# A change to a kernel

A Trainium2 kernel in raw Bass. Each change is traced through the code before it is run; then its result is given, and at the end why.

## The inputs

The reference program's inputs, by name, type and shape:

~~~text
x: float32 [6250, 256]
src: int32 [100000]
dst: int32 [100000]
edge_attr_20: float32 [100000, 20]
L0_gnn_Wf1: float32 [20, 256]
L0_gnn_bf1: float32 [256]
L0_gnn_Wf2: float32 [256, 256]
L0_gnn_bf2: float32 [256]
L0_gnn_Wu1: float32 [256, 256]
L0_gnn_bu1: float32 [256]
L0_gnn_Wu2: float32 [256, 256]
L0_gnn_bu2: float32 [256]
L0_gnn_gamma: float32 [256]
L0_gnn_beta: float32 [256]
L0_mix_Wqkv: float32 [256, 768]
L0_mix_Wproj: float32 [256, 256]
L0_mix_bproj: float32 [256]
L0_mix_ln_g: float32 [256]
L0_mix_ln_b: float32 [256]
L0_mix_Wg1: float32 [256, 64]
L0_mix_bg1: float32 [64]
L0_mix_Wg2: float32 [64, 256]
L0_mix_bg2: float32 [256]
L0_ffn_W_fx: float32 [256, 512]
L0_ffn_b_fx: float32 [512]
L0_ffn_W_x: float32 [256, 512]
L0_ffn_b_x: float32 [512]
L0_ffn_W_slice: float32 [64, 64]
L0_ffn_b_slice: float32 [64]
L0_ffn_W_q: float32 [64, 64]
L0_ffn_W_k: float32 [64, 64]
L0_ffn_W_v: float32 [64, 64]
L0_ffn_W_out: float32 [512, 256]
L0_ffn_b_out: float32 [256]
L0_ffn_temperature: float32 [1, 8, 1, 1]
~~~

## The kernel

This version passes the check below. Parts that the changes do not touch are left out, as marked.

~~~python
from contextlib import ExitStack
import concourse.bass as bass
from concourse import mybir
from concourse.alu_op_type import AluOpType as ALU
F32 = mybir.dt.float32
F32R = mybir.dt.float32r
I32 = mybir.dt.int32
ACT = mybir.ActivationFunctionType
X = mybir.AxisListType.X
ds = bass.ds
P = 128
NODES, C = 6250, 256
CB = C // P
NT = -(-NODES // P)
TAIL = NODES - (NT - 1) * P
NPAD = NT * P
GT = 7
NG = NT // GT
GC = GT * P
HC = GC // 2
EDGES, EF = 100000, 20
ET = 8
EC = ET * P
NCH = 2 * -(-EDGES // (2 * EC))
EPAD = NCH * EC
TRASH = NODES
PAD_SRC = NODES + P
# ... lines 28 to 33 stand in the diff
HG = FH * FG
HGB = HG // P
EPS = 1e-5
BIAS_ROWS = 33
XW = C + 2
def tail_cols(s, h):
    return max(0, min(HC, NODES - (NG - 1) * GC - h * HC))
# ... lines 41 to 52 left out
def combine_moments(nc, dve, m, t0, n, step, base):
    half = lambda k: m.raw[:, ds(t0, n), k]
    cut = lambda b: b[:, ds(t0, n)]
    s, d, q = (m.tmp[:, k, ds(t0, n)] for k in range(3))
    nc.vector.tensor_tensor(s, half(1), half(4), ALU.add).then_inc(step, 1)
    nc.vector.tensor_tensor(d, half(1), half(4), ALU.subtract).then_inc(step, 1)
    nc.vector.tensor_tensor(q, half(2), half(5), ALU.add).then_inc(step, 1)
    dve.wait_ge(step, base + 3)
# ... lines 61 to 63 left out
    nc.vector.tensor_scalar(q, q, 1.0 / C, EPS, ALU.mult, ALU.add).then_inc(step, 1)
    dve.wait_ge(step, base + 6)
    nc.vector.tensor_tensor(cut(m.rstd), q, d, ALU.add).then_inc(step, 1)
MOMENT_STEPS = 7
def clear_table(eng, g, k):
# ... lines 69 to 75 stand in the diff
    xn = sb("xn_a", [P, NT, C], F32)
    ones_f = sb("ones_f", [BIAS_ROWS, P], F32)
# ... lines 78 to 86 left out
    zero_ready = sem("a_zero_ready")
# ... lines 88 to 94 left out
    last = len(parts) - 1
    with nc.Block() as block:
        @block.sync
        def _(sp):
            for k, (t0, n) in enumerate(parts[:-1]):
                sp.dma_start(x[:, t0:t0 + n, :], split_rows(g.x_dram, t0, n)).then_inc(x_in[k], 16)
            sp.wait_ge(tail_clear, 1)
            sp.dma_start(x[0:TAIL, NT - 1, :], g.x_dram[(NT - 1) * P:NODES, :]).then_inc(x_in[last], 16)
            for k, (t0, n) in enumerate(parts):
                sp.wait_ge(xn_ready, t0 + n)
                sp.dma_start(split_rows(g.xn_dram, t0, n), xn[:, t0:t0 + n, :]).then_inc(xn_out, 16)
# ... lines 106 to 112 stand in the diff
            nc.gpsimd.affine_select(out=g.ident[:], in_=g.ident[:], compare_op=ALU.not_equal, fill=1.0,
                                    base=0, pattern=[[-1, P]], channel_multiplier=1)
            nc.gpsimd.affine_select(out=g.earlier[:], in_=g.earlier[:], compare_op=ALU.is_gt, fill=0.0,
                                    base=0, pattern=[[-1, P]], channel_multiplier=1)
            nc.gpsimd.iota(g.trash_i[:], pattern=[[0, 1]], base=TRASH, channel_multiplier=1)
        @block.scalar
        def _(act):
# ... lines 120 to 126 left out
            act.wait_ge(zero_ready, 1)
# ... lines 128 to 134 left out
        def _(dve):
# ... lines 136 to 141 left out
            def gather_stats(k):
# ... lines 143 to 149 left out
                dve.sem_inc(var_ready, 1)
            def normalise(k):
# ... lines 152 to 155 left out
                for t in range(t0, t0 + n):
                    nc.vector.tensor_scalar(xn[:, t, :], x[:, t, :], m.mean[:, t:t + 1],
                                            m.rstd[:, t:t + 1], ALU.subtract, ALU.mult).then_inc(xn_ready, 1)
# ... lines 159 to 217 left out
def is_first(v):
    return isinstance(v, int) and v == 0
def pair_tiles(k):
    return range(2 * k, min(2 * k + 2, GT))
def messages_and_attention(nc, sem, sb, g):
    HE = EC // 2
    PAIRS = ET // 2
# ... lines 225 to 230 left out
    src_row = sb("src_row", [P, 2, EC], I32)
    src_f = sb("src_f", [P, NCH * ET], F32)
# ... lines 233 to 249 stand in the diff
    cols_in = sem("e_cols_in")
    cols_ready = sem("e_cols_ready")
# ... lines 252 to 258 left out
    hid_made = sem("e_hid_made")
    hid_ready = sem("e_hid_ready")
# ... lines 261 to 266 stand in the diff
    out_ready = sem("e_out_ready")
    sum_made = sem("e_sum_made")
    sum_ready = sem("e_sum_ready")
    added = [sem(f"e_added{k}") for k in range(TABLES)]
    passed = sem("e_passed")
# ... lines 272 to 283 stand in the diff
    t_made, t_free = sem("m_t_made"), sem("m_t_free")
    k_made, k_free = sem("m_k_made"), sem("m_k_free")
# ... lines 286 to 294 left out
    stage = sem("m_stage")
# ... lines 296 to 300 left out
    def along(eng, chunk, scores=None, gram=None, context=None, output=None):
# ... lines 302 to 315 left out
        with eng.Fori(3 * PAIRS_PER_PASS, NCH // 2 - 1) as i:
            chunk(i, 0, False, lambda q: None)
            chunk(i, 1, False, lambda q: None)
        chunk(NCH // 2 - 1, 0, False, lambda q: None)
        chunk(NCH // 2 - 1, 1, True, lambda q: None)
    with nc.Block() as block:
        @block.sync
# ... lines 323 to 330 stand in the diff
                    for copy in range(3):
                        sp.dma_start(attr[32 * copy:32 * copy + EF, h, :],
                                     g.attr_T[:, ds(c * EC + h * HE, HE)]).then_inc(attr_in[h], 16)
                if not is_first(i):
# ... lines 335 to 340 stand in the diff
                    sp.wait_ge(t_made, T_SCORES + 4 * s + 4)
                    sp.wait_ge(stats, GT * s + GT)
                    load_stage(0 if isinstance(s, int) and s == NG - 1 else s + 1)
            def gram(s, slot):
                if slot == 12:
                    sp.wait_ge(gram_made, 1 + GT * s + GT)
                    load_stage(0 if isinstance(s, int) and s == NG - 1 else s + 1)
# ... lines 348 to 358 left out
            def output(s, slot):
# ... lines 360 to 362 left out
                if slot == 12 and not (isinstance(s, int) and s == NG - 1):
                    sp.wait_ge(presum_ready, 4 * s + 4)
                    load_stage(s + 1)
            sp.dma_start(src_i, g.src_cols).then_inc(cols_in, 16)
            sp.dma_start(dst_all[:], g.dst_cols).then_inc(cols_in, 16)
            sp.wait_ge(cleared, 2)
            for copy in range(3):
                sp.dma_start(wf1_raw[32 * copy:32 * copy + EF, :], g.w["gnn_Wf1"]).then_inc(wf1_in, 16)
            load_stage(0)
            along(sp, chunk, scores, gram, lambda: load_x(0), output)
            store_res(NG - 1)
            sp.wait_ge(res_out, 16 * NG)
        @block.gpsimd
        def _(pool):
            def gather(i, p):
                c = 2 * i + p
                pool.wait_ge(idx_ready, c + 1)
# ... lines 380 to 396 stand in the diff
                    if t % 2 == 0:
                        pool.wait_ge(sum_ready, PAIRS * c + t // 2 + 1)
                    k = t % TABLES
                    if is_first(c) and t < TABLES:
                        pool.wait_ge(g.table_clear[k], 16 * CLEARS)
                    else:
                        pool.wait_ge(added[k], 16 * (PER * c + t // TABLES))
                    pool.sem_inc(passed, 1)
# ... lines 405 to 413 stand in the diff
        @block.tensor
        def _(pe):
            T = nc.tensor
# ... lines 417 to 424 left out
            def filt(i, p, j):
# ... lines 426 to 429 left out
                if not (is_first(c) and j < 2):
                    pe.wait_ge(msg_ready, PAIRS * c + j - 1)
                for t in range(2):
                    out = fps[j % 2][:, ds(t * C, C)]
                    T.matmul(out, g.ones2[:], g.bf2[:], start=True, stop=False)
                    for f in range(CB):
                        mm = T.matmul(out, hidT[:, h, f, ds((2 * (j % 2) + t) * P, P)], g.wf2[:, f, :],
                                      start=False, stop=f == CB - 1)
# ... lines 438 to 451 stand in the diff
                    merge(i + p - 1, 1 - p, 3)
                work(0)
                filt(i, p, 1)
                merge(i, p, 0)
                if not last:
                    hidden(i + p, 1 - p, 0)
                work(1)
# ... lines 459 to 464 stand in the diff
                    hidden(i + p, 1 - p, 1)
                work(3)
            def turn_rows(out, rows, n_tiles):
                for t in range(n_tiles):
                    for b in range(CB):
                        mm = T.transpose(out[:, ds((t * CB + b) * P, P)], rows[:, t, ds(b * P, P)], g.ident[:])
# ... lines 471 to 477 left out
            def scores(s, slot):
                if slot < 4:
# ... lines 480 to 483 left out
                    turn_rows(bankT, xn[:, tiles[0]:tiles[-1] + 1, :], len(tiles)).then_inc(t_made, 1)
# ... lines 485 to 519 left out
            def context():
                pe.wait_ge(stage, 1)
# ... lines 522 to 534 left out
            def output(s, slot):
                t0, k0 = T_OUT + T_OUT_PER * s, K_OUT + K_OUT_PER * s
                if 1 <= slot < 5:
# ... lines 538 to 540 left out
                    turn_rows(bankT, xhat[:, k % 2, :, :], len(pair_tiles(k))).then_inc(t_made, 1)
# ... lines 542 to 563 left out
                if slot >= 12:
# ... lines 565 to 567 left out
                    for n, t in enumerate(pair_tiles(k)):
                        out = bankK[:, ds(n * C, C)]
                        T.matmul(out, g.ones2[:], g.bproj[:], start=True, stop=False)
                        for f in range(CB):
                            mm = T.matmul(out, gate[:, f, ds(t * P, P)], g.wproj[:, f, :],
# ... lines 573 to 581 stand in the diff
        def _(act):
            A = nc.scalar
            def silu(i, p, h):
                c = 2 * i + p
                act.wait_ge(hid_made, 2 * c + h + 1)
                if not is_first(c):
                    act.wait_ge(filt_made, PAIRS * (c - 1) + 2 * h + 2)
                for f in range(CB):
                    A.activation(hidT[:, h, f, :], hps[f][:], ACT.Silu, bias=g.bf1[:, f:f + 1]).then_inc(hid_ready, 1)
            def copy_sums(i, p, j):
                c = 2 * i + p
                act.wait_ge(sum_made, PAIRS * c + j + 1)
                if not is_first(i):
                    for k in range(TABLES):
# ... lines 596 to 613 stand in the diff
                A.activation(dst[:, :, ds(c0, n * P)].rearrange("p f (t n) -> p f t n", n=P),
                             bankT[:, 0:n * C].rearrange("p (t f n) -> p f t n", f=CB, n=P),
                             ACT.Copy).then_inc(t_free, 1)
            def scores(s, slot):
                if slot < 4:
                    act.wait_ge(t_made, T_SCORES + 4 * s + slot + 1)
                    copy_turned(g.xT, s * GC + slot * 2 * P, len(pair_tiles(slot)))
                if isinstance(s, int) and s == NG - 1 and slot == 14:
                    act.wait_ge(var_ready, 1)
                    A.activation(m.rstd[:], m.rstd[:], ACT.Sqrt).then_inc(std_ready, 1)
# ... lines 624 to 633 left out
            def output(s, slot):
# ... lines 635 to 640 left out
                if 5 <= slot < 7:
                    h = slot - 5
                    act.wait_ge(k_made, k0 + h + 1)
                    A.activation(hid[:, ds(h * HC, HC)], bankK[0:GH, 0:HC], ACT.Gelu,
                                 bias=g.bg1f[:, 0:1]).then_inc(k_free, 1)
                if 7 <= slot < 11:
                    j = slot - 7
                    h, f = j // CB, j % CB
# ... lines 649 to 659 stand in the diff
        def _(dve):
            V = nc.vector
            def split_attr(i, p, h):
                c = 2 * i + p
                dve.wait_ge(attr_in[h], 48 * (c + 1))
                if not is_first(c):
                    dve.wait_ge(hid_made, 2 * (c - 1) + h + 1)
                V.tensor_copy(attr_parts[:, h, :], attr[:, h, :]).then_inc(attr_rounded, 1)
                dve.wait_ge(attr_rounded, 2 * c + h + 1)
# ... lines 669 to 675 stand in the diff
                    dve.wait_ge(row_in[p], 16 * i + 16)
                    if not is_first(i):
                        dve.wait_ge(sum_made, PAIRS * (c - 1))
                for t in range(2 * j, 2 * j + 2):
                    row = src_row[:, p, ds(t * P, P)]
                    col = src_f[:, ds(c * ET + t, 1)]
                    V.tensor_scalar(same[:, p, t, :], row, col, None, ALU.is_equal)
# ... lines 683 to 685 left out
            def out_rows(i, p):
                c = 2 * i + p
                dve.wait_ge(same_ready, PAIRS * c + PAIRS)
                V.scalar_tensor_tensor(out=redirect[:], in0=rank[:], scalar=0.0, in1=to_trash[:, ds(c * ET, ET)],
                                       op0=ALU.is_gt, op1=ALU.mult).then_inc(redirected, 1)
                dve.wait_ge(redirected, c + 1)
                if not is_first(i):
                    for k in range(TABLES):
                        dve.wait_ge(added[k], 16 * PER * (c - 1))
# ... lines 695 to 702 stand in the diff
                V.tensor_tensor(msg[:, j % 2, :, :], fps[j % 2][:].rearrange("p (t c) -> p t c", c=C),
                                gathered[p][:, ds(2 * j, 2), :], ALU.mult).then_inc(msg_ready, 1)
            def chunk(i, p, last, work):
                for j in range(PAIRS):
                    message(i, p, j)
                    if j % 2 == 0 and not last:
# ... lines 709 to 716 stand in the diff
            def scores(s, slot):
                if slot < 4:
# ... lines 719 to 722 left out
                if 5 <= slot < 9:
# ... lines 724 to 727 left out
                    V.tensor_reduce(g.k_max[:, f, ds(2 * s + h, 1)], bankK[:, 0:n], X, ALU.max).then_inc(k_free, 1)
# ... lines 729 to 735 left out
                if slot == 10:
                    dve.wait_ge(k_made, K_FOLD + 1)
                    V.tensor_tensor(g.bg1f[:], bankK[0:GH, 0:1], g.bg1[:], ALU.add).then_inc(k_free, 1)
# ... lines 739 to 746 left out
                if slot == 13:
# ... lines 748 to 750 left out
                    dve.sem_inc(var_ready, 1)
            def gram(s, slot):
                if is_first(s) and slot == 0:
                    dve.wait_ge(std_ready, 1)
                if 4 <= slot < 4 + GT:
# ... lines 756 to 759 left out
                    V.tensor_copy(e_node[0:rows, t % 2, :], bankT[0:rows, 0:C]).then_inc(node_ready, 1)
                    dve.wait_ge(node_ready, GT * s + t + 1)
                    dve.sem_inc(t_free, 1)
            def context():
# ... lines 764 to 770 stand in the diff
                V.reciprocal(g.k_inv[:], g.k_tot[:]).then_inc(stage, 1)
                dve.wait_ge(stage, 3)
                dve.wait_ge(folded, CB + 1 + P // MD)
                dve.wait_ge(k_made, K_CTX + 1)
                for f in range(CB):
                    V.scalar_tensor_tensor(out=ctx_m[:, f, :], in0=bankK[:, ds(f * P, P)],
                                           scalar=g.k_inv[:, f:f + 1], in1=g.head_mask[:],
                                           op0=ALU.mult, op1=ALU.mult).then_inc(stage, 1)
                dve.wait_ge(stage, 3 + CB)
                dve.sem_inc(k_free, 1)
                dve.wait_ge(t_made, T_CTX + 1)
                V.tensor_copy(g.wqm[:], bankT[:].rearrange("p (b n) -> p b n", b=CB)).then_inc(t_free, 1)
                dve.wait_ge(rstd_ready, 1)
            def output(s, slot):
# ... lines 785 to 794 left out
                if 4 <= slot < 8:
                    k = slot - 4
                    if k == 0:
                        dve.wait_ge(x_in, 16 * (s + 1) + (16 if isinstance(s, int) and s == NG - 1 else 0))
                    tiles = pair_tiles(k)
                    here = slice(tiles[0], tiles[-1] + 1)
                    V.tensor_tensor(res[:, here, :], res[:, here, :], xn[:, here, :], ALU.add).then_inc(presum_ready, 1)
                if 8 <= slot < 12:
# ... lines 803 to 807 left out
                    V.tensor_tensor(cols, bankT[:, 0:HC], cols, ALU.mult).then_inc(t_free, 1)
                if slot >= 12:
# ... lines 810 to 814 left out
                    V.tensor_tensor(res[:, here, :], bankK[:, 0:len(tiles) * C].rearrange("p (t c) -> p t c", c=C),
                                    res[:, here, :], ALU.add).then_inc(res_ready, 1)
                    dve.wait_ge(res_ready, 4 * s + k + 1)
                    dve.sem_inc(k_free, 1)
            dve.sem_inc(t_free, 1)
# ... lines 820 to 832 stand in the diff
            V.tensor_tensor(wf1_parts[32:64, :], wf1_raw[32:64, :], wf1_parts[32:64, :].bitcast(F32),
# ... lines 834 to 839 stand in the diff
            along(dve, chunk, scores, gram, context, output)
def update_nodes(nc, sem, sb, g):
# ... lines 842 to 849 left out
    spread = sb("slice_bias_rows", [BIAS_ROWS, HG], F32)
# ... lines 851 to 865 left out
    turned = sem("u_turned")
# ... lines 867 to 892 left out
    with nc.Block() as block:
        @block.sync
        def _(sp):
            for s in range(NG):
                if s >= 2:
                    sp.wait_ge(turned, 4 * (s - 1))
# ... lines 899 to 902 left out
        def _(pe):
            pe.wait_ge(weights_in, 16 * len(weights))
            for s in range(NG):
                pe.wait_ge(agg_ready, s + 1)
                for k in range(4):
# ... lines 908 to 913 left out
                    mm.then_inc(turned, 1)
# ... lines 915 to 950 left out
        def _(act):
# ... lines 952 to 961 left out
            for s in range(NG):
                for k in range(4):
                    n = 2 if k < 3 else 1
                    act.wait_ge(turned, 4 * s + k + 1)
                    if s:
                        act.wait_ge(hid_made, 4 * s)
                    nc.scalar.activation(
                        aggT[:, :, ds(k * 2 * P, n * P)].rearrange("p f (t n) -> p f t n", n=P),
                        turn[k % 2][:, 0:n * C].rearrange("p (t f n) -> p f t n", f=CB, n=P),
                        ACT.Copy).then_inc(turn_copied, 1)
# ... lines 972 to 989 left out
        def _(dve):
            def fold_slices():
                dve.wait_ge(fold, 5)
                dve.wait_ge(folded, 1)
                nc.vector.tensor_tensor(heads(bias[:]), heads(g.ps[2][0:1, :]),
                                        b_slice[:].unsqueeze(1).to_broadcast([1, FH, FG]), ALU.add).then_inc(fold, 1)
# ... lines 996 to 1006 left out
                nc.vector.tensor_copy(spread[:], g.ps[3][0:BIAS_ROWS, :]).then_inc(fold, 1)
                dve.wait_ge(fold, 8)
                nc.vector.tensor_copy(g.logit_bias[:], spread[:]).then_inc(fold, 1)
# ... lines 1010 to 1013 left out
            def gather_sums(s):
                dve.wait_ge(parts_in[s % 2], 32 * (s // 2 + 1))
                a, b = part[s % 2]
                nc.vector.tensor_tensor(a[:], a[:], b[:], ALU.add).then_inc(agg_ready, 1)
# ... lines 1018 to 1027 left out
            for s in range(NG):
                if s + 1 < NG:
                    gather_sums(s + 1)
                for j in range(4):
                    h, f = j // CB, j % CB
                    dve.wait_ge(h_made, 4 * s + j + 1)
                    nc.vector.tensor_scalar(hT[:, f, ds(s * GC + h * HC, HC)], hps[f][:, 0:HC],
                                            g.bu2[:, f:f + 1], None, ALU.add).then_inc(h_ready, 1)
                    dve.wait_ge(h_ready, 4 * s + j + 1)
                    n = HC if s < NG - 1 else tail_cols(s, h)
                    nc.vector.bn_stats(raw[:, f, 2 * s + h, :],
                                       hT[:, f, ds(s * GC + h * HC, n)]).then_inc(stats, 1)
# ... lines 1040 to 1043 left out
            nc.vector.tensor_scalar(sd[:], mv[:, :, 1], EPS, None, ALU.add).then_inc(chain, 1)
# ... lines 1045 to 1052 left out
            nc.vector.tensor_tensor(shift[:], g.beta[:], shift[:], ALU.subtract).then_inc(chain, 1)
# ... lines 1054 to 1068 left out
def slice_tokens(nc, sem, sb, g):
# ... lines 1070 to 1072 left out
    turned = sem("h_turned")
# ... lines 1074 to 1079 left out
    sum_ready = sem("h_sum_ready")
# ... lines 1081 to 1119 left out
    with nc.Block() as block:
# ... lines 1121 to 1173 left out
        def _(act):
            A = nc.scalar
# ... lines 1176 to 1224 left out
        def _(dve):
# ... lines 1226 to 1231 left out
            def low_xT(t, r):
                dve.wait_ge(xT_high, t + 1)
                V.tensor_tensor(xTl[r % 2][:], blocks(tps[:, 0:C]), xTh[r % 2][:].bitcast(F32),
                                ALU.subtract).then_inc(xT_low, 1)
            def shift(t, r):
                dve.wait_ge(logit_made, t + 1)
                V.tensor_reduce(neg_max[r % 2][:], heads(lps[r % 2][:]), X, ALU.max, negate=True).then_inc(max_ready, 1)
                dve.wait_ge(max_ready, t + 1)
                V.tensor_tensor(heads(ex[r][:]), heads(lps[r % 2][:]), wide(neg_max[r % 2][:]),
                                ALU.add).then_inc(shifted, 1)
            def divide(t, r):
                dve.wait_ge(exp_ready, t + 1)
                V.tensor_reduce(tot[r % 2][:], heads(ex[r][:]), X, ALU.add).then_inc(sum_ready, 1)
                dve.wait_ge(sum_ready, t + 1)
# ... lines 1246 to 1265 left out
def slice_attention(nc, sem, sb, g):
# ... lines 1267 to 1293 left out
    with nc.Block() as block:
# ... lines 1295 to 1302 left out
        def _(dve):
            V = nc.vector
            for q in range(HGB):
                V.tensor_scalar(norm[:, q, 0:1], acc[q][:, C:C + 1], EPS, None, ALU.add).then_inc(vec, 1)
# ... lines 1307 to 1322 left out
            V.tensor_reduce(neg[:], heads(g.ps[7][0:FG, :]), X, ALU.max, negate=True).then_inc(vec, 1)
            dve.wait_ge(vec, 17)
            V.tensor_tensor(heads(at[:]), heads(g.ps[7][0:FG, :]), wide(neg[:]), ALU.add).then_inc(vec, 1)
            dve.wait_ge(expo, 1)
            V.tensor_reduce(tot[:], heads(at[:]), X, ALU.add).then_inc(vec, 1)
# ... lines 1328 to 1339 left out
        def _(act):
            act.wait_ge(vec, 18)
            nc.scalar.activation(at[:], at[:], ACT.Exp, scale=float(FD) ** -0.5).then_inc(expo, 1)
        @block.tensor
        def _(pe):
            T = nc.tensor
# ... lines 1346 to 1384 left out
def slice_output(nc, sem, sb, g):
# ... lines 1386 to 1388 left out
    high_ready = sem("j_high_ready")
    low_ready = sem("j_low_ready")
# ... lines 1391 to 1396 left out
    with nc.Block() as block:
        @block.tensor
        def _(pe):
            pe.wait_ge(m_ready, 2)
            for u in range(NT):
# ... lines 1402 to 1405 left out
                pe.wait_ge(high_ready, u + 1)
                for x, y in ((w_high, m_high), (w_high, m_low), (w_low, m_high)):
                    if x is w_low:
                        pe.wait_ge(low_ready, u + 1)
# ... lines 1410 to 1414 left out
        def _(act):
            for u in range(NT):
                if u >= 2:
                    act.wait_ge(multiplied, u - 1)
                nc.scalar.activation(w_high[u % 2][:], g.wT[:, :, ds(u * P, P)], ACT.Copy).then_inc(high_ready, 1)
        @block.vector
        def _(dve):
            nc.vector.tensor_copy(m_high[:], g.m_out[:]).then_inc(m_ready, 1)
            dve.wait_ge(m_ready, 1)
            nc.vector.tensor_tensor(m_low[:], g.m_out[:], m_high[:].bitcast(F32), ALU.subtract).then_inc(m_ready, 1)
            def low(u):
                dve.wait_ge(high_ready, u + 1)
                if u >= 2:
                    dve.wait_ge(multiplied, u - 1)
                nc.vector.tensor_tensor(w_low[u % 2][:], g.wT[:, :, ds(u * P, P)], w_high[u % 2][:].bitcast(F32),
                                        ALU.subtract).then_inc(low_ready, 1)
            def add(k):
# ... lines 1432 to 1434 left out
                nc.vector.tensor_tensor(here, yps[k % 8][:, 0:n * C].rearrange("p (t c) -> p t c", c=C), here,
                                        ALU.add).then_inc(ready, 1)
# ... lines 1437 to 1443 left out
        def _(sp):
# ... lines 1445 to 1449 left out
                done += 16
            sp.wait_ge(ready, -(-NT // 2))
# ... lines 1452 to 1458 stand in the diff
        def sb(name, shape, dt):
            return ctx.enter_context(nc.sbuf_tensor(name, shape, dt))
        def scoped(stage, *args):
            with ExitStack() as inner:
# ... lines 1463 to 1471 stand in the diff
        g.earlier = sb("earlier", [P, P], F32)
        g.trash_i = sb("trash_i", [P, 1], I32)
        g.mom = Moments(sb, "mom")
        g.ones2 = sb("ones2", [BIAS_ROWS, P], F32R)
        g.biases = []
        g.bf2, g.bproj, g.b_out = (bias_row(sb, g, name) for name in ("gnn_bf2", "mix_bproj", "ffn_b_out"))
# ... lines 1478 to 1484 stand in the diff
            g.k_max = sb_mix("k_max", [P, CB, 2 * NG], F32)
            g.neg_k_max = sb_mix("neg_k_max", [P, CB], F32)
            g.k_sum = sb_mix("k_sum", [P, CB, 2 * NG], F32)
            g.k_tot = sb_mix("k_tot", [P, CB], F32)
            g.k_inv = sb_mix("k_inv", [P, CB], F32)
            g.bg1f = sb_mix("bg1f", [GH, 1], F32)
            g.wg1f = sb_mix("wg1f", [P, CB, GH], F32)
# ... lines 1492 to 1506 left out
def kernel(**inputs):
# ... lines 1508 to 1511 left out
    attr_T = np.zeros((EF, EPAD), np.float32)
    attr_T[:, :EDGES] = a["edge_attr_20"].T
    src = np.full((EPAD,), PAD_SRC, np.int32)
    src[:EDGES] = a["src"]
    dst = np.zeros((EPAD,), np.int32)
    dst[:EDGES] = a["dst"]
    arrays = {
# ... lines 1519 to 1524 stand in the diff
    weights["ffn_W_xT"] = np.ascontiguousarray(weights.pop("ffn_W_x").reshape(C, FH, FD).transpose(2, 1, 0))
    nc = bacc.Bacc("TRN2", target_bir_lowering=False, num_devices=1)
    declare = lambda name, v: nc.dram_tensor(name, v.shape, mybir.dt.from_np(v.dtype), kind="ExternalInput").ap()
# ... lines 1528 to 1530 left out
    out = nc.dram_tensor("out", (NODES, C), F32, kind="ExternalOutput").ap()
    gps_layer(nc, w, out=out, **io)
    r = run_bass_kernel_spmd(nc, [arrays], core_ids=[0])
    return r.results[0]["out"]
~~~

## The check

Each version is built for the chip and then run in the instruction-level simulator with its race detector on. The run must end, and the outputs must be finite and agree with the reference within bounds. A version can fail by a data race, a semaphore race, a deadlock, NaN or inf, wrong values, a read of memory that it has not written, or a refusal by the build. The simulator fills memory that was never written with NaN and refuses most reads of bytes that still belong to an earlier tile. The race detector takes semaphore waits and drains, with what follows from them, as order. Queue order serves between TensorE's matmuls and transposes, except in the row-tile case below; on another engine it does not order a compute instruction's write after an earlier compute instruction's read, whatever the distance. It also counts as data races, when nothing orders them, two engines on one PSUM bank and 32-partition quadrant, reads included; two matmuls from different row tiles of one tiling mode into one bank and quadrant; and two Pool instructions in which different Q7 cores both read or both write the same 16 partitions, the cores being counted from each operand's start partition. A wait on an engine's compute instruction covers its earlier compute instructions. Most reads of SBUF or PSUM bytes last written under another tensor's name are refused, padding included.

## Change 1, to the kernel above

~~~diff
--- before.py
+++ after.py
@@ -28,6 +28,8 @@
 ROWS = -(-(PAD_SRC + 1) // P) * P
 CLEARS = 8
 TABLES = 2
+WINDOWED = 2
+NW = NCH * WINDOWED
 MH, MD = 8, 32
 GH = C // 4
 FH, FD, FG = 8, 64, 64
@@ -69,7 +71,7 @@
     flat = g.sums_dram[k].rearrange("(p r) c -> p (r c)", p=P)
     width = g.zeros.shape[1]
     for n in range(CLEARS):
-        eng.dma_start(flat[:, n * width:(n + 1) * width], g.zeros[:]).then_inc(g.table_clear[k], 16)
+        eng.dma_start(flat[:, n * width:(n + 1) * width], g.zeros).then_inc(g.table_clear[k], 16)
 def first_layernorm(nc, sem, sb, g):
     parts = [(12 * k, 12) for k in range(4)] + [(NT - 1, 1)]
     x = sb("x_rows_a", [P, NT, C], F32)
@@ -106,7 +108,7 @@
             sp.wait_ge(xn_out, 16 * len(parts))
         @block.gpsimd
         def _(pool):
-            nc.gpsimd.memset(g.zeros[:], 0.0).then_inc(zero_ready, 1)
+            nc.gpsimd.memset(g.zeros, 0.0).then_inc(zero_ready, 1)
             nc.gpsimd.memset(g.ident[:], 0.0).then_inc(filled, 1)
             nc.gpsimd.memset(g.earlier[:], 1.0).then_inc(filled, 1)
             pool.wait_ge(filled, 2)
@@ -233,17 +235,29 @@
     to_trash = sb("to_trash", [P, NCH * ET], F32)
     trash_f = sb("trash_f", [P, 1], F32)
     dst_all = sb("dst_all", [P, NCH * ET], I32)
-    dst_idx = [sb(f"dst_idx{p}", [P, ET], I32) for p in range(2)]
+    dst_idx = [sb(f"dst_idx{p}", [P, ET - WINDOWED], I32) for p in range(2)]
+    late_idx = [sb(f"late_idx{p}", [P, WINDOWED], I32) for p in range(2)]
+    dst_row = sb("dst_row", [P, WINDOWED * P], I32)
+    window = sb("window", [P, WINDOWED, C], F32)
+    spread = sb("spread", [P, WINDOWED, P], F32)
+    window_row = sb("window_row", [P, NW], F32)
+    base_i = sb("base_i", [1, NW], I32)
+    wide_i = sb("wide_i", [1, 1], I32)
     out_idx = [sb(f"out_idx{p}", [P, ET], I32) for p in range(2)]
     hidT = sb("hidT", [P, 2, CB, HE], F32)
     gathered = [sb(f"gathered{p}", [P, ET, C], F32) for p in range(2)]
     msg = sb("msg", [P, 2, 2, C], F32)
-    same = sb("same", [P, 2, ET, P], F32)
+    msg_high = sb("msg_high", [P, 2, 2, C], F32R)
+    msg_low = sb("msg_low", [P, 2, 2, C], F32R)
+    same = sb("same", [P, 2, ET, P], F32R)
     rank = sb("rank", [P, ET], F32)
     rank_scr = sb("rank_scr", [P, ET, P], mybir.dt.bfloat16)
     redirect = sb("redirect", [P, ET], F32)
     summed = [sb(f"summed{p}", [P, ET, C], F32) for p in range(2)]
     src_i = summed[0][:].rearrange("p t c -> p (t c)")[:, 0:NCH * ET].bitcast(I32)
+    dst_w = gathered[0][:].rearrange("p t c -> p (t c)")[:, 0:NW]
+    extremes = sb("extremes", [NCH, 2, WINDOWED], F32)
+    ends_all = gathered[0][:].rearrange("p t c -> p (t c)")[:, NW:3 * NW].rearrange("p (k n) -> p k n", k=2)
     hps = [g.ps[0], g.ps[1]]
     fps = [g.ps[2], g.ps[3]]
     sps = g.ps[4]
@@ -261,6 +275,21 @@
     filt_made = sem("e_filt_made")
     idx_ready = sem("e_idx_ready")
     rows_in = [[sem(f"e_rows_in{p}{h}") for h in range(2)] for p in range(2)]
+    WIN_ENDS, WIN_DONE = 5, 9
+    widest = sb("widest", [1, 1], F32)
+    late_in = sem("e_late_in")
+    late_ready = sem("e_late_ready")
+    window_in = sem("e_window_in")
+    dst_row_in = sem("e_dst_row_in")
+    spread_ready = sem("e_spread_ready")
+    spread_made = sem("e_spread_made")
+    spread_out = sem("e_spread_out")
+    high_ready = sem("e_high_ready")
+    low_ready = sem("e_low_ready")
+    win_turned = sem("e_win_turned")
+    win_step = sem("e_win_step")
+    ends_out = sem("e_ends_out")
+    ends_in = sem("e_ends_in")
     msg_ready = sem("e_msg_ready")
     same_ready = sem("e_same_ready")
     redirected = sem("e_redirected")
@@ -272,12 +301,11 @@
     xn = sb("xn_stage", [P, GT, C], F32)
     res = sb("res_stage", [P, GT, C], F32)
     turnedT = sb("turnedT", [P, CB, GC], F32)
-    e_node = sb("e_node", [P, 2, C], F32)
-    gramT = sb("gramT", [P, CB, C], F32)
     ctx_m = sb("ctx_m", [P, CB, P], F32)
     xhat = sb("xhat", [P, 2, 2, C], F32)
+    e_node, gramT = xhat[:, 0, :, :], xhat[:, 1, :, :]
     hid = sb("hid", [GH, GC], F32)
-    gate = sb("gate", [P, CB, GC], F32)
+    gate = g.gate
     bankT, bankK, bankG = g.ps[5], g.ps[6], g.ps[7]
     m = g.mom
     stage_in = sem("m_stage_in")
@@ -323,8 +351,20 @@
         def _(sp):
             def load_stage(s):
                 sp.dma_start(xn[:], split_rows(g.xn_dram, s * GT, GT)).then_inc(stage_in, 16)
+            def load_window(c):
+                if not is_first(c):
+                    sp.wait_ge(spread_ready, c)
+                sp.dma_start(dst_row[:], g.dst_late[ds(c, 1), :].to_broadcast([P, WINDOWED * P]))\
+                  .then_inc(dst_row_in, 16)
+                if not is_first(c):
+                    sp.wait_ge(spread_made, c)
+                for k in range(WINDOWED):
+                    base = sp.value_load(base_i[0:1, ds(WINDOWED * c + k, 1)], min_val=0, max_val=NPAD - P)
+                    sp.dma_start(window[:, k, :], g.xn_dram[ds(base, P), :]).then_inc(window_in, 16)
             def chunk(i, p, last, work):
                 c = 2 * i + p
+                if not is_first(c):
+                    load_window(c)
                 for h in range(2):
                     if not is_first(c):
                         sp.wait_ge(attr_ready, 2 * (c - 1) + h + 1)
@@ -335,6 +375,9 @@
                     sp.wait_ge(same_ready, PAIRS * (c - 1))
                 sp.dma_start(src_row[:, p, :],
                              g.src_rows[ds(c, 1), :].to_broadcast([P, EC])).then_inc(row_in[p], 16)
+                if is_first(c):
+                    sp.wait_ge(win_step, WIN_DONE)
+                    load_window(0)
                 work(0)
             def scores(s, slot):
                 if slot == 12:
@@ -380,17 +423,31 @@
                 if not is_first(i):
                     pool.wait_ge(msg_ready, PAIRS * (c - 1))
                 pool.sem_inc(passed, 1)
-                for t in range(ET):
+                for t in range(ET - WINDOWED):
                     nc.gpsimd.indirect_dma_start(
                         gathered[p][:, t, :], None, g.xn_dram,
                         bass.IndirectOffsetOnAxis(ap=dst_idx[p][:, t:t + 1], axis=0)
                     ).then_inc(rows_in[p][t // PAIRS], 16)
                     yield
+            def late_rows(i, p):
+                c = 2 * i + p
+                pool.wait_ge(spread_out, c + 1)
+                pool.sem_inc(passed, 1)
+                with pool.If(is_wide > 0):
+                    pool.wait_ge(late_ready, c + 1)
+                    pool.sem_inc(passed, 1)
+                    for k in range(WINDOWED):
+                        nc.gpsimd.indirect_dma_start(
+                            gathered[p][:, ET - WINDOWED + k, :], None, g.xn_dram,
+                            bass.IndirectOffsetOnAxis(ap=late_idx[p][:, k:k + 1], axis=0)).then_inc(late_in, 16)
+                with pool.Else():
+                    pool.sem_inc(late_in, 16 * WINDOWED)
+                pool.sem_inc(passed, 1)
             def chunk(i, p, last, work):
                 c = 2 * i + p
                 ahead = None if last else gather(i + p, 1 - p)
                 for t in range(ET):
-                    if ahead:
+                    if ahead and t < ET - WINDOWED:
                         next(ahead)
                     if t == 0:
                         pool.wait_ge(out_ready, c + 1)
@@ -405,9 +462,14 @@
                     nc.gpsimd.indirect_dma_start(
                         g.sums_dram[k], bass.IndirectOffsetOnAxis(ap=out_idx[p][:, t:t + 1], axis=0),
                         summed[p][:, t, :], None, compute_op=ALU.add).then_inc(added[k], 16)
+                if not last:
+                    late_rows(i + p, 1 - p)
             nc.gpsimd.memset(attr[:], 0.0).then_inc(cleared, 1)
+            pool.wait_ge(win_step, WIN_DONE)
+            is_wide = pool.value_load(wide_i[0:1, 0:1], min_val=0, max_val=1)
             for _g in gather(0, 0):
                 pass
+            late_rows(0, 0)
             along(pool, chunk)
             for k in range(TABLES):
                 pool.wait_ge(added[k], 16 * PER * NCH)
@@ -438,14 +500,28 @@
                 mm.then_inc(filt_made, 1)
             def merge(i, p, j):
                 c = 2 * i + p
-                pe.wait_ge(msg_ready, PAIRS * c + j + 1)
+                pe.wait_ge(low_ready, PAIRS * c + j + 1)
                 pe.wait_ge(same_ready, PAIRS * c + j + 1)
-                if not (is_first(c) and j == 0):
+                if j == 2:
+                    if isinstance(c, int) and c == NCH - 1:
+                        pe.wait_ge(sum_ready, PAIRS * c + j)
+                    else:
+                        pe.wait_ge(spread_out, c + 2)
+                elif not (is_first(c) and j == 0):
                     pe.wait_ge(sum_ready, PAIRS * c + j)
                 for t in range(2):
-                    mm = T.matmul(sps[:, ds(t * C, C)], same[:, p, 2 * j + t, :], msg[:, j % 2, t, :],
-                                  start=True, stop=True)
+                    for k, half in enumerate((msg_high, msg_low)):
+                        mm = T.matmul(sps[:, ds(t * C, C)], same[:, p, 2 * j + t, :], half[:, j % 2, t, :],
+                                      start=k == 0, stop=k == 1)
                 mm.then_inc(sum_made, 1)
+            def spread_rows(c):
+                pe.wait_ge(spread_ready, c + 1)
+                pe.wait_ge(window_in, 16 * WINDOWED * (c + 1))
+                if not is_first(c):
+                    pe.wait_ge(sum_ready, PAIRS * (c - 1) + 2)
+                for k in range(WINDOWED):
+                    mm = T.matmul(sps[:, ds(k * C, C)], spread[:, k, :], window[:, k, :], start=True, stop=True)
+                mm.then_inc(spread_made, 1)
             def chunk(i, p, last, work):
                 filt(i, p, 0)
                 if not is_first(2 * i + p):
@@ -459,6 +535,8 @@
                 filt(i, p, 2)
                 merge(i, p, 1)
                 work(2)
+                if not last:
+                    spread_rows(2 * i + p + 1)
                 filt(i, p, 3)
                 merge(i, p, 2)
                 if not last:
@@ -573,9 +651,15 @@
                                           start=False, stop=f == CB - 1)
                     mm.then_inc(k_made, 1)
             pe.sem_inc(gram_made, 1)
+            pe.wait_ge(win_step, 1)
+            for k in range(WINDOWED):
+                mm = T.transpose(bankT[0:NCH, ds(k * P, P)], dst_w.rearrange("p (c t) -> p t c", t=WINDOWED)[:, k, :],
+                                 g.ident[:])
+            mm.then_inc(win_turned, 1)
             pe.wait_ge(wf1_ready, 2)
             hidden(0, 0, 0)
             hidden(0, 0, 1)
+            spread_rows(0)
             along(pe, chunk, scores, gram, context, output)
             merge(NCH // 2 - 1, 1, 3)
         @block.scalar
@@ -596,18 +680,33 @@
                         act.wait_ge(added[k], 16 * PER * (c - 1))
                 A.activation(summed[p][:, ds(2 * j, 2), :], sps[:].rearrange("p (t c) -> p t c", c=C),
                              ACT.Copy).then_inc(sum_ready, 1)
+            def high_half(i, p, j):
+                c = 2 * i + p
+                act.wait_ge(msg_ready, PAIRS * c + j + 1)
+                A.activation(msg_high[:, j % 2, :, :], msg[:, j % 2, :, :], ACT.Copy).then_inc(high_ready, 1)
+            def copy_rows(c, p):
+                act.wait_ge(spread_made, c + 1)
+                if not (isinstance(c, int) and c < 2):
+                    act.wait_ge(msg_ready, PAIRS * (c - 1))
+                A.activation(gathered[p][:, ds(ET - WINDOWED, WINDOWED), :],
+                             sps[:].rearrange("p (t c) -> p t c", c=C), ACT.Copy).then_inc(spread_out, 1)
             def chunk(i, p, last, work):
+                high_half(i, p, 0)
                 if not is_first(2 * i + p):
                     copy_sums(i + p - 1, 1 - p, 3)
                 work(0)
                 if not last:
                     silu(i + p, 1 - p, 0)
+                high_half(i, p, 1)
                 copy_sums(i, p, 0)
                 work(1)
+                high_half(i, p, 2)
                 copy_sums(i, p, 1)
                 work(2)
                 if not last:
+                    copy_rows(2 * i + p + 1, 1 - p)
                     silu(i + p, 1 - p, 1)
+                high_half(i, p, 3)
                 copy_sums(i, p, 2)
                 work(3)
             def copy_turned(dst, c0, n):
@@ -649,11 +748,18 @@
                     act.wait_ge(k_made, k0 + 2 + j + 1)
                     A.activation(gate[:, f, ds(h * HC, HC)], bankK[:, 0:HC], ACT.Sigmoid,
                                  bias=g.bg2[:, f:f + 1]).then_inc(k_free, 1)
+            act.wait_ge(win_step, WIN_ENDS)
+            with nc.allow_non_contiguous_dma(reason="four hundred numbers"):
+                act.dma_start(g.ends_dram.rearrange("k (c t) -> c k t", t=WINDOWED), extremes[:]).then_inc(ends_out, 16)
+            act.wait_ge(ends_out, 16)
+            act.dma_start(ends_all.rearrange("p k n -> p (k n)"),
+                         g.ends_dram.rearrange("(a k) n -> a (k n)", a=1).to_broadcast([P, 2 * NW])).then_inc(ends_in, 16)
             act.wait_ge(attr_rounded, 1)
             for k in range(1, TABLES):
                 clear_table(act, g, k)
             silu(0, 0, 0)
             silu(0, 0, 1)
+            copy_rows(0, 0)
             along(act, chunk, scores, gram, None, output)
             copy_sums(NCH // 2 - 1, 1, 3)
         @block.vector
@@ -669,7 +775,23 @@
                 V.tensor_tensor(attr_parts[64:SPAN, h, :], attr[64:SPAN, h, :],
                                 attr_parts[64:SPAN, h, :].bitcast(F32), ALU.subtract).then_inc(attr_ready, 1)
             def dst_columns(i, p):
-                V.tensor_copy(dst_idx[p][:], dst_all[:, ds((2 * i + p) * ET, ET)]).then_inc(idx_ready, 1)
+                V.tensor_copy(dst_idx[p][:], dst_all[:, ds((2 * i + p) * ET, ET - WINDOWED)]).then_inc(idx_ready, 1)
+            def late_columns(i, p):
+                V.tensor_copy(late_idx[p][:], dst_all[:, ds((2 * i + p) * ET + ET - WINDOWED, WINDOWED)])\
+                 .then_inc(late_ready, 1)
+            def indicate(c):
+                dve.wait_ge(dst_row_in, 16 * (c + 1))
+                if not is_first(c):
+                    dve.wait_ge(spread_made, c)
+                for k in range(WINDOWED):
+                    op = V.tensor_scalar(spread[:, k, :], dst_row[:, ds(k * P, P)],
+                                         window_row[:, ds(WINDOWED * c + k, 1)], None, ALU.is_equal)
+                op.then_inc(spread_ready, 1)
+            def low_half(i, p, j):
+                c = 2 * i + p
+                dve.wait_ge(high_ready, PAIRS * c + j + 1)
+                V.tensor_tensor(msg_low[:, j % 2, :, :], msg[:, j % 2, :, :], msg_high[:, j % 2, :, :].bitcast(F32),
+                                ALU.subtract).then_inc(low_ready, 1)
             def equal(i, p, j):
                 c = 2 * i + p
                 if j == 0:
@@ -695,8 +817,12 @@
                 V.tensor_tensor(out_idx[p][:], redirect[:], src_f[:, ds(c * ET, ET)], ALU.add).then_inc(out_ready, 1)
             def message(i, p, j):
                 c = 2 * i + p
-                if j % 2 == 0:
-                    dve.wait_ge(rows_in[p][j // 2], 16 * PAIRS * (i + 1))
+                if j == 0:
+                    dve.wait_ge(rows_in[p][0], 16 * 4 * (i + 1))
+                if j == 2:
+                    dve.wait_ge(rows_in[p][1], 16 * 2 * (i + 1))
+                if j == 3:
+                    dve.wait_ge(late_in, 16 * WINDOWED * (c + 1))
                 dve.wait_ge(filt_made, PAIRS * c + j + 1)
                 if not (is_first(c) and j < 2):
                     dve.wait_ge(sum_made, PAIRS * c + j - 1)
@@ -709,8 +835,13 @@
                         split_attr(i + p, 1 - p, j // 2)
                     if j == 2 and not (isinstance(i, int) and i == NCH // 2 - 1):
                         dst_columns(i + 1, p)
+                    if j == 3 and not (isinstance(i, int) and i == NCH // 2 - 1):
+                        late_columns(i + 1, p)
                     if not last:
+                        if j == 0:
+                            indicate(2 * i + p + 1)
                         equal(i + p, 1 - p, j)
+                    low_half(i, p, j)
                     work(j)
                 if not last:
                     out_rows(i + p, 1 - p)
@@ -764,7 +895,7 @@
                 dve.wait_ge(std_ready, 1)
                 V.reciprocal(m.rstd[:], m.rstd[:]).then_inc(rstd_ready, 1)
                 dve.wait_ge(gram_made, 1 + NT)
-                V.tensor_copy(gramT[:].rearrange("p b n -> p (b n)"), bankG[:]).then_inc(stage, 1)
+                V.tensor_copy(gramT.rearrange("p b n -> p (b n)"), bankG[:]).then_inc(stage, 1)
                 dve.wait_ge(k_free, 1 + K_CTX)
                 V.tensor_reduce(g.k_tot[:], g.k_sum[:], X, ALU.add).then_inc(stage, 1)
                 dve.wait_ge(stage, 2)
@@ -820,13 +951,24 @@
             dve.sem_inc(k_free, 1)
             V.memset(wf1_raw[:], 0.0).then_inc(cleared, 1)
             dve.wait_ge(cols_in, 32)
-            dst_columns(0, 0)
-            dst_columns(0, 1)
+            V.tensor_copy(dst_w.rearrange("p (c t) -> p c t", t=WINDOWED),
+                          dst_all[:].rearrange("p (c t) -> p c t", t=ET)[:, :, ET - WINDOWED:ET]).then_inc(win_step, 1)
+            for p in range(2):
+                dst_columns(0, p)
+                late_columns(0, p)
             V.tensor_copy(src_f[:], src_i).then_inc(cols_ready, 1)
             V.tensor_copy(trash_f[:], g.trash_i[:]).then_inc(cols_ready, 1)
             dve.wait_ge(cols_ready, 2)
             V.tensor_scalar(to_trash[:], src_f[:], trash_f[:, 0:1], -1.0, ALU.subtract, ALU.mult).then_inc(cols_ready, 1)
             dve.wait_ge(cols_ready, 3)
+            dve.wait_ge(win_turned, 1)
+            turned = bankT[0:NCH, 0:WINDOWED * P].rearrange("c (t e) -> c t e", e=P)
+            V.tensor_reduce(extremes[:, 0, :], turned, X, ALU.min).then_inc(win_step, 1)
+            V.tensor_reduce(extremes[:, 1, :], turned, X, ALU.max).then_inc(win_step, 1)
+            dve.wait_ge(win_step, 3)
+            V.tensor_scalar(extremes[:, 0, :], extremes[:, 0, :], float(NPAD - P), None, ALU.min).then_inc(win_step, 1)
+            dve.wait_ge(win_step, 4)
+            V.tensor_tensor(extremes[:, 1, :], extremes[:, 1, :], extremes[:, 0, :], ALU.subtract).then_inc(win_step, 1)
             dve.wait_ge(wf1_in, 48)
             V.tensor_copy(wf1_parts[:], wf1_raw[:]).then_inc(wf1_ready, 1)
             dve.wait_ge(wf1_ready, 1)
@@ -834,6 +976,14 @@
                             ALU.subtract).then_inc(wf1_ready, 1)
             split_attr(0, 0, 0)
             split_attr(0, 0, 1)
+            dve.wait_ge(ends_in, 16)
+            V.tensor_copy(base_i[:], ends_all[0:1, 0, :]).then_inc(win_step, 1)
+            V.tensor_reduce(widest[:], ends_all[0:1, 1, :], X, ALU.max).then_inc(win_step, 1)
+            V.tensor_scalar(window_row[:], ends_all[:, 0, :], trash_f[:, 0:1], float(-TRASH), ALU.add,
+                            ALU.add).then_inc(win_step, 1)
+            dve.wait_ge(win_step, 8)
+            V.tensor_scalar(wide_i[:], widest[:], float(P), None, ALU.is_ge).then_inc(win_step, 1)
+            indicate(0)
             for j in range(PAIRS):
                 equal(0, 0, j)
             out_rows(0, 0)
@@ -1452,7 +1602,7 @@
             sp.dma_start(g.out_dram[whole * P:NODES, :], g.res[0:TAIL, whole, :]).then_inc(stored[1], 16)
             sp.wait_ge(stored[0], done)
             sp.wait_ge(stored[1], 16)
-def gps_layer(nc, w, x, attr_T, src_rows, src_cols, dst_cols, out):
+def gps_layer(nc, w, x, attr_T, src_rows, src_cols, dst_cols, dst_late, out):
     with ExitStack() as ctx:
         def sem(name):
             return ctx.enter_context(nc.semaphore(name))
@@ -1463,9 +1613,10 @@
                 stage(nc, sem, lambda *a: inner.enter_context(nc.sbuf_tensor(*a)), *args)
         g = Shared()
         g.w, g.x_dram, g.attr_T, g.out_dram = w, x, attr_T, out
-        g.src_rows, g.src_cols, g.dst_cols = src_rows, src_cols, dst_cols
+        g.src_rows, g.src_cols, g.dst_cols, g.dst_late = src_rows, src_cols, dst_cols, dst_late
         g.xn_dram = nc.dram_tensor("xn_rows", [NPAD, C], F32).ap()
         g.res_dram = nc.dram_tensor("res_rows", [NPAD, C], F32).ap()
+        g.ends_dram = nc.dram_tensor("window_ends", [2, NW], F32).ap()
         g.sums_dram = [nc.dram_tensor(f"sums{k}", [ROWS, C], F32).ap() for k in range(TABLES)]
         g.ps = [ctx.enter_context(nc.psum_tensor(f"bank{b}", [P, 512], F32)) for b in range(8)]
         g.ident = sb("ident", [P, P], F32)
@@ -1478,7 +1629,8 @@
         with ExitStack() as mixing:
             sb_mix = lambda *a: mixing.enter_context(nc.sbuf_tensor(*a))
             g.weights = mixing_weights(sb_mix, g)
-            g.zeros = sb_mix("zeros", [P, ROWS // P * C // CLEARS], F32)
+            g.gate = sb_mix("gate", [P, CB, GC], F32)
+            g.zeros = g.gate[:].rearrange("p f n -> p (f n)")[:, 0:ROWS // P * C // CLEARS]
             g.table_clear = [sem(f"table_clear{k}") for k in range(TABLES)]
             scoped(first_layernorm, g)
             g.xT = sb_mix("xT", [P, CB, NPAD], F32)
@@ -1519,6 +1671,7 @@
         "x": a["x"], "attr_T": attr_T, "src_rows": src.reshape(NCH, EC),
         "src_cols": np.ascontiguousarray(src.reshape(-1, P).T),
         "dst_cols": np.ascontiguousarray(dst.reshape(-1, P).T),
+        "dst_late": np.ascontiguousarray(dst.reshape(NCH, EC)[:, EC - WINDOWED * P:]),
     }
     weights = {k[3:]: v for k, v in a.items() if k.startswith("L0_")}
     weights["mix_WqT"] = np.ascontiguousarray(weights["mix_Wqkv"][:, :C].T)
~~~

### Trace

1. Hunks in order.
- Constants: WINDOWED=2, NCH=2·49=98, NW=196.
- `g.zeros` becomes a view of `g.gate`.
- New buffers are late_idx, dst_row, window, spread, window_row, base_i, wide_i, msg_high/low (F32R), extremes and widest. `same` becomes F32R. dst_w and ends_all are views in gathered[0].
- Fifteen or so semaphores are added. e_node and gramT become views of xhat.
- SP gets `load_window`. Pool gathers six tiles per chunk and adds `late_rows` under If/Else.
- PE merges two halves, adds `spread_rows` on sps, and transposes dst_w into bankT.
- Act gets `high_half`, `copy_rows` and the ends DMAs. DVE gets `indicate`, `low_half`, `late_columns` and the extremes chain.
- The host adds dst_late, and DRAM adds window_ends.

2. Does zeros fit, and is gate overwritten during a clear? ROWS=50·128=6400, so width is 50·256/8=1600 floats against gate's 2·896=1792. Act first writes gate in `output`. Before that it ran copy_sums, which waits `added[k]`, and Pool issued those adds only after `g.table_clear[k]` reached 16·CLEARS. Both tables are covered, so the order holds.

3. xhat views. e_node is xhat[:,0] and gramT is xhat[:,1]. DVE's `context` waits gram_made 1+NT, k_made K_CTX+1 and t_made T_CTX+1, all before output may write xhat. PE's lines using gramT are left out. The printed waits cover context's two products.

4. win_step count: dst_w copy 1, reductions 2 and 3, clamp 4, subtract 5 (WIN_ENDS), base_i 6, widest 7, window_row 8, wide_i 9 (WIN_DONE). Each dependent step waits: 3, 4, 8. The transposes wait 1 and DVE waits win_turned. Shapes: input [128,98] at step 2, output bankT[0:98,128] twice, viewed [98,2,128] and reduced to [98,2]. The DMA "k (c t) -> c k t" gives [98,2,2], matching extremes. The read back waits ends_out 16. ends_all is floats 196..587 of gathered[0], clear of dst_w at 0..195.

5. Who overwrites those views? Pool waits WIN_DONE before gather(0,0). Act's copy_rows(0,0) writes floats 1536..2047, clear of both. PE's later write to bankT in scores, despite the early `dve.sem_inc(t_free, 1)`, comes after spread_rows(0), which waits spread_ready 1, and DVE issues that after the reductions.

6. Values. window_row = base + (6250+p) − 6250 = base+p. The base is clamped to 6144, so rows reach 6271 = NPAD−1. The span is taken after the clamp, and ≥128 makes is_wide 1. dst_late's column k·128+e matches the partition order of tiles 6 and 7. The padded edges have dst 0, which is in the window at base 0. spread as lhsT gives row e = xn[dst[e]]. If dst is unsorted, the wide branch overwrites with real gathers after spread_out.

7. sps order per chunk: merge 0, merge 1, spread(c+1), merge 2, merge 3.
- spread_rows(c') waits sum_ready 4(c'−1)+2. merge(c,2) waits spread_out c+2, and at c=97, where no spread exists, sum_ready 4c+2. merge(c,3) waits 4c+3.
- Suspicion: merge(0,0) has no sps wait, while copy_rows(0,0) may still read the bank. It waits low_ready 1, DVE's low_half waits high_ready 1, and Act's high_half(0,0,0) follows copy_rows on Act. That wait covers the earlier instruction, so the bank is free.
- Accumulation: for each t, the high half has start and the low half stop. t=1's start clears bits of a finished t=0 group, which leaves its data, as the Trainium skill's page "PSUM — Partial Sum Buffer" states.

8. Message halves. message(c,j) waits sum_made 4c+j−1, that is merge(j−2), whose low_ready wait covers both halves' reads of msg. high_half waits msg_ready, so msg_high's old reader is finished. low_half waits high_ready, which also gives DVE its read after its own write.
`same` in F32R holds 0 and 1. Lines 683 to 685, which make rank, are left out. With no wait printed after the write of same, they cannot be shown to read it.

9. Gather counts. The generator yields six times, with next at t=0..5. rows_in[p][0] gets four DMAs: 64(i+1). rows_in[p][1] gets two: 32(i+1). dst_idx is rewritten after j=2's wait, when both have been passed.

10. late_in. Wide: two DMAs of 16; narrow: sem_inc 32; the wait is 32(c+1). Can chunk c+1's DMAs fill chunk c's count? late_rows(c+1) follows Pool's t=6 wait for sum_ready 4c+4, which needs message(c,3), which needed late_in 32(c+1). One chunk is in flight at a time. late_idx is rewritten at j=3 after that same wait. late_ready is 2 at the start and c+3 after chunk c, against a need of c+1.

11. copy_rows(c) writes gathered[p] tiles 6 and 7 after msg_ready 4(c−1), the end of chunk c−2. For c=0 and 1 there is no earlier reader. The wide gather waits spread_out c+1.

12. SP. load_window(c) waits spread_ready c before dst_row and spread_made c before window. Counts are 16(c+1) and 32(c+1), one set in flight. indicate(c) waits spread_made c before overwriting spread. base_i is read after WIN_DONE.

13. Deadlock at start: SP issues wf1, attr and src_row before waiting for WIN_DONE. DVE needs win_turned (PE), wf1_in, attr_in and ends_in (Act, after win_step 5). None needs load_window(0). Then indicate(0), spread_rows(0), copy_rows(0,0) and late_rows(0,0) follow in turn.

14. Deadlock in a middle chunk c. Act high0 needs message(c,0), which needs filt0 and merge(c−1,2). silu(c+1,0) needs hidden after merge(c,0), which needs only high0 and copy(c−1,3), both earlier on Act. high1, high2 and high3 need filt1..3 and merges 0 and 1, whose Act inputs are earlier. copy_rows precedes silu(c+1,1), whose hidden follows merge(c,2) with its spread_out wait. message(c,3) needs late_in, hence sum_ready 4c, copied at chunk c's start. SP's load_window(c+1) needs spread_made c+1 from PE chunk c−1, before DVE's chunk c. Last chunk: no spread, no late rows, and high_half(3), low_half(3) and the final merge still run. No cycle appears.

15. Space: added about 13.6 KB (halves 8, window 2, spread 1, dst_row 1, window_row and base_i 1.5). Saved: 6400 bytes of zeros and 4 KB of e_node and gramT. Net is about 3 KB. The total cannot be formed, as many allocations are left out. The semaphore total is likewise unseen.

16. Operand legality: the F32R matmul has both operands F32R, each written by Act or DVE as F32R. The spread matmul is F32 on both sides. No Pool operand is in PSUM. DMA uses SBUF and DRAM only.

17. Weighing: no fault was found. The riskiest new access is merge(0,0) into sps behind copy_rows(0,0), closed by `pe.wait_ge(low_ready, PAIRS * c + j + 1)`. What remains is unseen space and the builder's view of the If/Else. The forecast is a pass.

Verdict before the run: it passes the check (chance of passing: 77 in 100).

### Result

The version passed the check.

## Why change 1 passed

A near version deadlocked:

~~~text
DeadlockException: Deadlock detected!
simulate(): machine quiescent with 17 timeline(s) still parked — deadlock:
  core 0 I-10441: parked on SemWait { wait: SyncWait { sync_type: semaphore, id: 129, ant_name: Some("e_attr_rounded"), wait_mode: sem_ge_imm, wait_value: Some(1), wait_reg: None }, receive_overhead_ns: 4 }
  core 0 I-12556: parked on SemWait { wait: SyncWait { sync_type: semaphore, id: 150, ant_name: Some("e_win_turned"), wait_mode: sem_ge_imm, wait_value: Some(1), wait_reg: None }, receive_overhead_ns: 7 }
[cut]
~~~

From that version to this one (the hunks that bear on the fault; one other is left out):

~~~diff
--- before.py
+++ after.py
@@ -376,4 +376,7 @@
                 sp.dma_start(src_row[:, p, :],
                              g.src_rows[ds(c, 1), :].to_broadcast([P, EC])).then_inc(row_in[p], 16)
+                if is_first(c):
+                    sp.wait_ge(win_step, WIN_DONE)
+                    load_window(0)
                 work(0)
             def scores(s, slot):
@@ -410,12 +413,4 @@
                 sp.dma_start(wf1_raw[32 * copy:32 * copy + EF, :], g.w["gnn_Wf1"]).then_inc(wf1_in, 16)
             load_stage(0)
-            sp.wait_ge(win_step, WIN_ENDS)
-            with nc.allow_non_contiguous_dma(reason="four hundred numbers"):
-                sp.dma_start(g.ends_dram.rearrange("k (c t) -> c k t", t=WINDOWED), extremes[:]).then_inc(ends_out, 16)
-            sp.wait_ge(ends_out, 16)
-            sp.dma_start(ends_all.rearrange("p k n -> p (k n)"),
-                         g.ends_dram.rearrange("(a k) n -> a (k n)", a=1).to_broadcast([P, 2 * NW])).then_inc(ends_in, 16)
-            sp.wait_ge(win_step, WIN_DONE)
-            load_window(0)
             along(sp, chunk, scores, gram, lambda: load_x(0), output)
             store_res(NG - 1)
@@ -656,7 +652,4 @@
                     mm.then_inc(k_made, 1)
             pe.sem_inc(gram_made, 1)
-            pe.wait_ge(wf1_ready, 2)
-            hidden(0, 0, 0)
-            hidden(0, 0, 1)
             pe.wait_ge(win_step, 1)
             for k in range(WINDOWED):
@@ -664,4 +657,7 @@
                                  g.ident[:])
             mm.then_inc(win_turned, 1)
+            pe.wait_ge(wf1_ready, 2)
+            hidden(0, 0, 0)
+            hidden(0, 0, 1)
             spread_rows(0)
             along(pe, chunk, scores, gram, context, output)
@@ -753,4 +749,10 @@
                     A.activation(gate[:, f, ds(h * HC, HC)], bankK[:, 0:HC], ACT.Sigmoid,
                                  bias=g.bg2[:, f:f + 1]).then_inc(k_free, 1)
+            act.wait_ge(win_step, WIN_ENDS)
+            with nc.allow_non_contiguous_dma(reason="four hundred numbers"):
+                act.dma_start(g.ends_dram.rearrange("k (c t) -> c k t", t=WINDOWED), extremes[:]).then_inc(ends_out, 16)
+            act.wait_ge(ends_out, 16)
+            act.dma_start(ends_all.rearrange("p k n -> p (k n)"),
+                         g.ends_dram.rearrange("(a k) n -> a (k n)", a=1).to_broadcast([P, 2 * NW])).then_inc(ends_in, 16)
             act.wait_ge(attr_rounded, 1)
             for k in range(1, TABLES):
~~~

The startup order is where this could most easily have broken. DVE runs `dve.wait_ge(win_turned, 1)` before it produces `wf1_ready`, so the transposes must not sit behind that semaphore. PE now issues them, with their `mm.then_inc(win_turned, 1)`, before `pe.wait_ge(wf1_ready, 2)`.

The near version had these reversed: PE waited for `wf1_ready` 2, DVE for `win_turned` 1. The message shows the wait on `e_win_turned` for 1. The parked wait on `e_attr_rounded` is likely Act's, a consequence, since `split_attr` follows on DVE. PE's wait is in the cut part or not printed.

Its SP lines held a second cycle, hidden by the first: SP waited for `WIN_DONE` before `along`, whose first chunk loads `attr`. DVE's `split_attr(0, 0, 0)` needs `attr_in` at 48 before it can bring `win_step` to 9. Here the wait and `load_window(0)` follow the attr and `src_row` loads inside `chunk`. The ends transfers moved to Act, ahead of its `attr_rounded` wait. A run with only one cycle mended: not run.

The deciding rule comes from the code: an engine stopped at a wait issues nothing after it, so no wait may depend on its own later work.

On a chip. No chip run of this version is shown, and a pass in the simulator leaves that open.

The trace in hindsight. The forecast was right. Step 13 decided it: "None needs load_window(0)" closes the SP cycle, but it lists "win_turned (PE)" without checking that the transposes precede PE's `wf1_ready` wait.

Step 14 is false where it says merge(c,0) "needs only high0 and copy(c−1,3)": it also waits `low_ready` and `same_ready`, each at 4c+1, and `low_half` follows `indicate(c+1)` on DVE, which needs SP's row and `spread_made` c+1. Those are available, so no cycle results. Step 1's "Fifteen or so semaphores" is 13.

Steps 3 and 8 rested partly on left-out lines. The result settles the doubts over space and the If/Else for this build.

To carry over. When a change adds a setup chain that crosses engines before the main loop, list each engine's startup waits in program order, and check that the work each wait needs is not placed behind a wait that can be met only after that work.
